# Selective state-space scan block with a gated, weight-quantised feed-forward layer

A Trainium2 kernel in raw Bass, and a series of changes to it. Each change is traced through the code, then its result is given.

The kernel handles four sequences in two groups of two; for each group the engines take 32 scan steps, one for each pair of 16 states and two channel halves. The scalar engine makes the decays and spreads B, GpSimd multiplies the drives, the vector engine scans and weighs, and the tensor engine spreads B and C and sums the output in `ysum`. Two PSUM banks, `work[0]` and `work[1]`, are handed round in the fixed order of `work_tiles()`: the tensor engine fills a tile and increments `full`, the reader increments `read`, and a fill waits until the bank's previous tile has been read. In the first group's loop the feed-forward weights in `wstage` are summed, rounded, clipped and transposed between scan steps, and group 0's feed-forward layer runs in the second group's loop. Every engine follows its own program, and counting semaphores alone order them against each other and against the loads.

## The inputs

The reference program's inputs, by name, type and shape:

~~~text
x: float32 [4, 256, 256]
ctx_1024: float32 [4, 256, 128]
L0_xattn_in_proj_w: float32 [256, 128]
L0_xattn_conv_w: float32 [256, 4]
L0_xattn_conv_b: float32 [256]
L0_xattn_x_proj_w: float32 [40, 256]
L0_xattn_dt_proj_w: float32 [256, 8]
L0_xattn_dt_proj_b: float32 [256]
L0_xattn_A_log: float32 [256, 16]
L0_xattn_D: float32 [256]
L0_ffn_gate_w: float32 [1024, 256]
L0_ffn_gate_b: float32 [1024]
L0_ffn_val_w: float32 [1024, 256]
L0_ffn_val_b: float32 [1024]
L0_ffn_out_w: float32 [256, 1024]
L0_ffn_out_b: float32 [256]
~~~

## The kernel

This version passes the check below.

~~~python
from contextlib import ExitStack
import concourse.bass as bass
from concourse import mybir
F32 = mybir.dt.float32
BF16 = mybir.dt.bfloat16
I32 = mybir.dt.int32
ALU = mybir.AluOpType
ACT = mybir.ActivationFunctionType
AX = mybir.AxisListType
P = 128
B, L, DM, DI = 4, 256, 128, 256
G, BG = 2, 2
EH, LB = DI // P, L // P
NS, DR, TAPS = 16, 8, 4
GT = BG * LB
W = BG * L
HID = 4 * DI
HT = HID // P
BANK = 512
CH = HID // BANK
MAGIC = 12582912.0
RSQRT_SEED = float(0x5F3759DF)
EPS = 1e-5
FLOOR = 1e-5
QMAX = 127.0
NDR = 3
NST = 3
NWS = 4
UNITS = NS * EH
CROW = P
BIAS_AT = (20, 21, 25, 26, 30, 31)
SPLIT = 96
def work_tiles():
    order = ["ctx0", "conv0", "conv1", "xproj", "dtw", "xc00", "xc01", "proj0", "pre00", "pre01",
             "ctx1", "xc10", "xc11", "z0", "z1", "z2", "z3", "proj1", "pre10", "pre11", "wsum"]
    order += [f"w{m}{k}" for m in "gvo" for k in range(4)]
    for g in range(G):
        order += [f"acol{g}", f"q{g}0", f"q{g}1"]
        order += [f"gate{g}{t}{c}" for t in range(GT) for c in range(CH)]
        order += [f"val{g}{t}{c}" for t in range(GT) for c in range(CH)]
        for t in range(GT):
            order += [f"gt{g}{t}{k}" for k in range(CH)] + [f"out{g}{t}"]
    return {name: (i % 2, i // 2) for i, name in enumerate(order)}
def block_program(nc, x, ctx, in_proj_w, conv_w, conv_b, x_proj_w, dt_proj_w, dt_proj_b, A_log, D,
                  gate_w, gate_b, val_w, val_b, out_w, out_b, out):
    TILE = work_tiles()
    stack = ExitStack()
    with stack:
        def sb(name, shape, dt=F32):
            return stack.enter_context(nc.sbuf_tensor(name, shape, dt))
        def pb(name, shape, dt=F32):
            return stack.enter_context(nc.psum_tensor(name, shape, dt))
        def sem(name):
            return stack.enter_context(nc.semaphore(name))
        ident = sb("ident", [P, P])
        ones = sb("ones", [P, P])
        pick = sb("pick", [CROW, 2 * NS], BF16)
        sel = sb("sel", [CROW, 2 * NS, P], BF16)
        ctx_in = sb("ctx_in", [P, B * LB, DM])
        x_in = sb("x_in", [P, B * LB, DI])
        inproj = sb("inproj", [P, EH, DM])
        convw = sb("convw", [P, EH, TAPS])
        convb = sb("convb", [P, EH])
        xproj = sb("xproj", [DR + 2 * NS, DI])
        dtw = sb("dtw", [P, EH, DR])
        dtb = sb("dtb", [P, EH])
        alog = sb("alog", [P, EH, NS])
        dskip = sb("dskip", [P, EH])
        wstage = sb("wstage", [P, 3, HT * DI])
        gw = wstage[:, 0].rearrange("p (t d) -> p t d", t=HT)
        vw = wstage[:, 1].rearrange("p (t d) -> p t d", t=HT)
        ow = wstage[:, 2].rearrange("p (t h) -> p t h", t=EH)
        gbias = sb("gbias", [SPLIT, HID])
        vbias = sb("vbias", [SPLIT, HID])
        obias = sb("obias", [P, DI])
        wtap = sb("wtap", [P, TAPS, EH, DM])
        wtapT = sb("wtapT", [P, TAPS, EH, P])
        ctxT = sb("ctxT", [P, G, BG, L + TAPS - 1])
        xpM = sb("xpM", [P, EH, CROW])
        dtwT = sb("dtwT", [DR, EH, P])
        u = sb("u", [P, G, EH, W])
        proj = sb("proj", [CROW, W])
        split_hi = sb("split_hi", [CROW, W], BF16)
        split_mid = sb("split_mid", [CROW, W], BF16)
        cparts = sb("cparts", [CROW, G, W], BF16)
        bsb = sb("bsb", [P, 2, W])
        pre = sb("pre", [P, 2, W])
        mag = sb("mag", [P, 2, W])
        lnw = sb("lnw", [P, 2, W])
        delta = sb("delta", [P, G, EH, W])
        du = sb("du", [P, G, EH, W])
        aneg = sb("aneg", [P, EH, NS])
        skip = sb("skip", [P, G, EH, W])
        drive = sb("drive", [P, NDR, EH, W])
        state = sb("state", [P, NST, W])
        wstate = sb("wstate", [P, NWS, W])
        stats = sb("stats", [P, B * LB, 6])
        mv = sb("mv", [P, B * LB, 2])
        nv = sb("nv", [P, 4, B * LB])
        xhat = sb("xhat", [P, B * LB, DI])
        szT = sb("szT", [P, G, GT, DI])
        wabs = sb("wabs", [P, 4])
        wgam = sb("wgam", [P, 4])
        wrec = sb("wrec", [P, 4])
        junk = xhat[:].rearrange("p t d -> p (t d)")
        gwT = sb("gwT", [P, 2, HID], BF16)
        vwT = sb("vwT", [P, 2, HID], BF16)
        owT = sb("owT", [P, HT, DI], BF16)
        grow = sb("grow", [SPLIT, HID], BF16)
        vrow = sb("vrow", [SPLIT, HID], BF16)
        bpart = wtapT[:].rearrange("p k h e -> p (k h e)").bitcast(BF16)[0:SPLIT].rearrange("p (m n) -> p m n", m=2)
        x1 = xhat[:, 0:GT]
        hn = xhat[:, GT:2 * GT]
        x1b = ctx_in[:].rearrange("p c d -> p (c d)").rearrange("p (t d) -> p t d", t=GT)
        gam = sb("gam", [P, 8, GT])
        ahi = sb("ahi", [P, 2, GT], BF16)
        apart = sb("apart", [P, GT, SPLIT])
        acol = sb("acol", [SPLIT, W], BF16)
        qT = sb("qT", [P, 2, W], BF16)
        gv = wstage[:, 0:2].rearrange("p a b -> p (a b)").rearrange("p (t h) -> p t h", t=GT)
        gT = sb("gT", [P, 2, HT, P], BF16)
        fin = wtap[:].rearrange("p k h e -> p (k h e)").rearrange("p (t d) -> p t d", t=GT)
        work = [pb(f"work{i}", [P, BANK]) for i in range(2)]
        decay = [pb(f"decay{i}", [P, BANK]) for i in range(2)]
        bwide = pb("bwide", [P, BANK])
        cwide = pb("cwide", [P, BANK])
        ysum = pb("ysum", [P, GT, DI])
        s_first, s_small = sem("in_proj_and_taps_loaded"), sem("small_inputs_loaded")
        s_ctx = [sem(f"ctx_loaded{g}") for g in range(G)]
        s_x = [sem(f"x_loaded{g}") for g in range(G)]
        s_w, s_bias = sem("weights_loaded"), sem("biases_loaded")
        s_out = sem("out_stored")
        s_pool, s_dve, s_act = sem("pool_chain"), sem("dve_chain"), sem("act_chain")
        s_ident, s_const = sem("ident_ready"), sem("constants_ready")
        full = [sem(f"work_full{i}") for i in range(2)]
        read = [sem(f"work_read{i}") for i in range(2)]
        s_wtap = sem("wtap_ready")
        s_xhat = sem("xhat_ready")
        s_cparts = sem("cparts_ready")
        s_expln = sem("exp_and_ln_ready")
        s_du = sem("du_ready")
        s_skip = sem("skip_ready")
        s_decay = sem("decay_ready")
        s_forget = sem("first_decays_zero")
        s_sel = sem("selector_ready")
        s_bwide, s_bsb = sem("bwide_ready"), sem("bsb_ready")
        s_drive = sem("drive_ready")
        s_scan = sem("scan_done")
        s_cwide = sem("cwide_ready")
        s_wst = sem("wstate_ready")
        s_ysum = sem("ysum_steps")
        s_gated = sem("ysum_read")
        s_wabs, s_wrec, s_wmag, s_wclip = (sem(n) for n in ("wabs_ready", "wrec_ready", "wmag_ready", "wclip_ready"))
        s_bpool, s_bact = sem("bias_pool_steps"), sem("bias_act_steps")
        s_x1, s_x1b = sem("x1_ready"), sem("x1b_ready")
        s_apart, s_q, s_deq = sem("apart_ready"), sem("q_ready"), sem("dequant_ready")
        s_gq = sem("gq_ready")
        s_fin = sem("fin_ready")
        block = stack.enter_context(nc.Block())
        def wait_full(eng, name):
            bank, k = TILE[name]
            eng.wait_ge(full[bank], k + 1)
            return work[bank]
        def release(ins, name):
            ins.then_inc(read[TILE[name][0]], 1)
        def wait_read(eng, name):
            bank, k = TILE[name]
            eng.wait_ge(read[bank], k + 1)
        @block.sync
        def _(sp):
            ctx_v = ctx.rearrange("b (c p) d -> p (b c) d", p=P)
            x_v = x.rearrange("b (c p) d -> p (b c) d", p=P)
            for g in range(G):
                sp.dma_start(ctx_in[:, g * GT:(g + 1) * GT], ctx_v[:, g * GT:(g + 1) * GT]).then_inc(s_ctx[g], 16)
            for g in range(G):
                sp.dma_start(x_in[:, g * GT:(g + 1) * GT], x_v[:, g * GT:(g + 1) * GT]).then_inc(s_x[g], 16)
            sp.wait_ge(s_small, 16 * 6)
            sp.dma_start(gw, gate_w.rearrange("(t p) d -> p t d", p=P)).then_inc(s_w, 16)
            sp.dma_start(vw, val_w.rearrange("(t p) d -> p t d", p=P)).then_inc(s_w, 16)
            sp.dma_start(ow, out_w.rearrange("(t p) d -> p t d", p=P)).then_inc(s_w, 16)
            row = lambda v, n: v.rearrange("(a n) -> a n", a=1).to_broadcast([n, v.shape[0]])
            sp.dma_start(gbias[:], row(gate_b, SPLIT)).then_inc(s_bias, 16)
            sp.dma_start(vbias[:], row(val_b, SPLIT)).then_inc(s_bias, 16)
            sp.dma_start(obias[:], row(out_b, P)).then_inc(s_bias, 16)
            out_v = out.rearrange("b (c p) d -> p (b c) d", p=P)
            for k in range(G * GT):
                sp.wait_ge(s_fin, k + 1)
                sp.dma_start(out_v[:, k], fin[:, k % GT]).then_inc(s_out, 16)
            sp.wait_ge(s_out, 16 * G * GT)
        @block.gpsimd
        def _(pool):
            done = [0]
            def link(ins):
                done[0] += 1
                ins.then_inc(s_pool, 1)
                pool.wait_ge(s_pool, done[0])
            link(nc.gpsimd.memset(ident[:], 0.0))
            nc.gpsimd.affine_select(out=ident[:], in_=ident[:], compare_op=ALU.not_equal, fill=1.0, base=0,
                                    pattern=[[-1, P]], channel_multiplier=1).then_inc(s_ident, 1)
            nc.gpsimd.memset(xpM[:], 0.0)
            nc.gpsimd.memset(ctxT[:, :, :, 0:TAPS - 1], 0.0)
            link(nc.gpsimd.memset(pick[:], 0.0))
            for j in range(1, 4):
                link(nc.gpsimd.affine_select(out=pick[:], in_=pick[:], compare_op=ALU.not_equal, fill=1.0,
                                             base=-32 * j, pattern=[[-1, 2 * NS]], channel_multiplier=1))
            nc.gpsimd.memset(ones[:], 1.0)
            nc.gpsimd.memset(apart[:], 0.0)
            nc.gpsimd.memset(cparts[:], 0.0).then_inc(s_const, 1)
            def skip_terms(g):
                for eh in range(EH):
                    wait_read(pool, f"xc{g}{eh}")
                    nc.gpsimd.tensor_scalar(skip[:, g, eh], u[:, g, eh], dskip[:, eh:eh + 1], 1.0,
                                            ALU.mult, ALU.mult).then_inc(s_skip, 1)
            pool.wait_ge(s_small, 16 * 6)
            skip_terms(0)
            def scan_drive(m):
                if m % NS == 0:
                    pool.wait_ge(s_du, EH * (m // NS + 1))
                pool.wait_ge(s_bsb, m + 1)
                if m >= NDR:
                    pool.wait_ge(s_scan, EH * (m - NDR + 1))
                nc.gpsimd.tensor_tensor(drive[:, m % NDR], du[:, m // NS],
                                        bsb[:, m % 2].unsqueeze(1).to_broadcast([P, EH, W]),
                                        ALU.mult).then_inc(s_drive, 1)
            def scale_biases():
                pool.wait_ge(s_bias, 48)
                pool.wait_ge(s_wrec, 1)
                for m, v in enumerate((gbias, vbias)):
                    nc.gpsimd.tensor_scalar(v[:], v[:], wrec[0:SPLIT, m:m + 1], 1.0,
                                            ALU.mult, ALU.mult).then_inc(s_bpool, 1)
            def bias_rest(k):
                for m, v in enumerate((gbias, vbias)):
                    pool.wait_ge(s_bact, 2 * k + m + 1)
                    nc.gpsimd.tensor_tensor(v[:], v[:], bpart[:, m], ALU.subtract).then_inc(s_bpool, 1)
            def residual(g):
                pool.wait_ge(s_x1, g + 1)
                if g:
                    pool.wait_ge(s_fin, GT * g)
                for t in range(GT):
                    last = nc.gpsimd.tensor_tensor(x1b[:, t], x1[:, t], obias[:], ALU.add)
                last.then_inc(s_x1b, 1)
            for g in range(G):
                for n in range(NS):
                    scan_drive(g * NS + n)
                    if g == 0 and n == 4:
                        skip_terms(1)
                    if g == 0 and n == 8:
                        scale_biases()
                    if g == 0 and n == 12:
                        bias_rest(0)
                    if g == 0 and n == 14:
                        bias_rest(1)
                    if g == 1 and n == 2:
                        residual(0)
            residual(1)
        @block.scalar
        def _(act):
            done = [0]
            def link(ins):
                done[0] += 1
                ins.then_inc(s_act, 1)
                act.wait_ge(s_act, done[0])
            act.dma_start(inproj[:], in_proj_w.rearrange("(h p) d -> p h d", p=P)).then_inc(s_first, 16)
            act.dma_start(convw[:], conv_w.rearrange("(h p) k -> p h k", p=P)).then_inc(s_first, 16)
            for dst, src in ((xproj, x_proj_w),
                             (dtw, dt_proj_w.rearrange("(h p) k -> p h k", p=P)),
                             (convb, conv_b.rearrange("(h p) -> p h", p=P)),
                             (dtb, dt_proj_b.rearrange("(h p) -> p h", p=P)),
                             (alog, A_log.rearrange("(h p) k -> p h k", p=P)),
                             (dskip, D.rearrange("(h p) -> p h", p=P))):
                with nc.allow_non_contiguous_dma(reason="a few hundred numbers"):
                    act.dma_start(dst[:], src).then_inc(s_small, 16)
            for k in range(2):
                t = wait_full(act, f"conv{k}")
                release(nc.scalar.activation(wtapT[:, 2 * k:2 * k + 2].rearrange("p k h e -> p (k h e)"), t[:],
                                             ACT.Copy), f"conv{k}")
            act.wait_ge(s_const, 1)
            nc.scalar.activation(sel[:], pick[:].unsqueeze(2).to_broadcast([CROW, 2 * NS, P]),
                                 ACT.Copy).then_inc(s_sel, 1)
            t = wait_full(act, "xproj")
            v = t[:, 0:EH * 64].rearrange("p (h k) -> p h k", h=EH)
            for j in range(1, 4):
                nc.scalar.activation(xpM[:, :, 32 * j:32 * j + 2 * NS], v[:, :, DR:DR + 2 * NS], ACT.Copy)
            release(nc.scalar.activation(xpM[:, :, 0:DR], v[:, :, 0:DR], ACT.Copy), "xproj")
            t = wait_full(act, "dtw")
            release(nc.scalar.activation(dtwT[:], t[0:DR, 0:EH * P].rearrange("p (h e) -> p h e", h=EH), ACT.Copy), "dtw")
            def channels(g):
                for eh in range(EH):
                    t = wait_full(act, f"xc{g}{eh}")
                    release(nc.scalar.activation(u[:, g, eh], t[:], ACT.Silu, bias=convb[:, eh:eh + 1]), f"xc{g}{eh}")
            def projections(g):
                t = wait_full(act, f"proj{g}")
                if g:
                    act.wait_ge(s_cparts, g)
                release(nc.scalar.activation(proj[:], t[0:CROW, :], ACT.Copy), f"proj{g}")
            def pre_delta(g, eh):
                t = wait_full(act, f"pre{g}{eh}")
                if g:
                    act.wait_ge(s_du, EH * (g - 1) + eh + 1)
                nc.scalar.activation(mag[:, eh], t[:], ACT.Abs, bias=dtb[:, eh:eh + 1])
                release(nc.scalar.activation(pre[:, eh], t[:], ACT.Identity, bias=dtb[:, eh:eh + 1]), f"pre{g}{eh}")
            def exp_ln(g, eh):
                wait_read(act, f"pre{g}{eh}")
                link(nc.scalar.activation(mag[:, eh], mag[:, eh], ACT.Exp, scale=-1.0))
                nc.scalar.activation(lnw[:, eh], mag[:, eh], ACT.Ln, bias=1.0).then_inc(s_expln, 1)
            def spread_b(m):
                act.wait_ge(s_bwide, m + 1)
                if m >= 2:
                    act.wait_ge(s_drive, m - 1)
                nc.scalar.activation(bsb[:, m % 2], bwide[:], ACT.Copy).then_inc(s_bsb, 1)
            def gates(k):
                t = wait_full(act, f"z{k}")
                g, b = divmod(k, BG)
                release(nc.scalar.activation(szT[:, g, b * LB:(b + 1) * LB].rearrange("p c e -> p (c e)"), t[:],
                                             ACT.Silu), f"z{k}")
            def decays(i):
                g, j = divmod(i, UNITS)
                n, eh = divmod(j, EH)
                if j < EH:
                    act.wait_ge(s_du, EH * g + eh + 1)
                if i == 0:
                    act.wait_ge(s_forget, 1)
                if i >= 2:
                    act.wait_ge(s_scan, i - 1)
                v = decay[i % 2][:].rearrange("p (b l) -> p b l", b=BG)
                d = delta[:, g, eh].rearrange("p (b l) -> p b l", b=BG)
                nc.scalar.activation(v[:, :, 1:L], d[:, :, 1:L], ACT.Exp,
                                     scale=aneg[:, eh, n:n + 1]).then_inc(s_decay, 1)
            def weight_sum(m):
                if m == 0:
                    act.wait_ge(s_w, 48)
                else:
                    act.wait_ge(s_wabs, m)
                nc.scalar.activation(junk, (gw, vw, ow)[m].rearrange("p a b -> p (a b)"), ACT.Abs,
                                     accum_out=wabs[:, m:m + 1]).then_inc(s_wabs, 1)
            def weight_round(m):
                act.wait_ge(s_wrec, 1)
                v = (gw, vw, ow)[m].rearrange("p a b -> p (a b)")
                nc.scalar.activation(v, v, ACT.Copy, bias=MAGIC, scale=wrec[:, m:m + 1]).then_inc(s_wmag, 1)
            def weight_rows(m, k):
                name = f"w{'gvo'[m]}{k}"
                t = wait_full(act, name)
                if m < 2:
                    dst = (gwT, vwT)[m][:, k // 2, (k % 2) * BANK:(k % 2 + 1) * BANK]
                else:
                    dst = owT[:, 2 * k:2 * k + 2].rearrange("p h d -> p (h d)")
                release(nc.scalar.activation(dst, t[:], ACT.Copy, bias=-MAGIC), name)
            def bias_part(k, m):
                v, rows = ((gbias, grow), (vbias, vrow))[m]
                act.wait_ge(s_bpool, 2 * k + m + 1)
                r = slice(32 * k, 32 * k + 32)
                last = nc.scalar.activation(rows[r], v[r], ACT.Copy)
                if k < 2:
                    last = nc.scalar.activation(bpart[:, m], v[:], ACT.Copy)
                last.then_inc(s_bact, 1)
            def ffn_columns(g):
                name = f"acol{g}"
                t = wait_full(act, name)
                release(nc.scalar.activation(acol[:], t[0:SPLIT, :], ACT.Copy), name)
                for k in range(2):
                    t = wait_full(act, f"q{g}{k}")
                    release(nc.scalar.activation(qT[:, :, k * 2 * P:(k + 1) * 2 * P],
                                                 t[:].rearrange("p (d t) -> p d t", d=2), ACT.Copy, bias=-MAGIC),
                            f"q{g}{k}")
            def ffn_silu(g, t, c):
                name = f"gate{g}{t}{c}"
                bank = wait_full(act, name)
                if t == 0 and c == 0:
                    act.wait_ge(s_deq, g + 1)
                release(nc.scalar.activation(gv[:, t, c * BANK:(c + 1) * BANK], bank[:], ACT.Silu,
                                             scale=gam[:, 2, t:t + 1]), name)
            def ffn_hidden(g, step):
                t, k = divmod(step, 3)
                if k == CH:
                    return
                name = f"gt{g}{t}{k}"
                bank = wait_full(act, name)
                release(nc.scalar.activation(gT[:, t % 2, 4 * k:4 * k + 4].rearrange("p h t -> p (h t)"), bank[:],
                                             ACT.Copy, bias=-MAGIC), name)
            act.wait_ge(s_small, 16 * 6)
            channels(0)
            projections(0)
            pre_delta(0, 0)
            pre_delta(0, 1)
            nc.scalar.preload_act_table_set("natural_log_exp_and_others")
            link(nc.scalar.activation(aneg[:], alog[:], ACT.Exp))
            link(nc.scalar.activation(aneg[:], aneg[:], ACT.Copy, scale=-1.0))
            exp_ln(0, 0)
            exp_ln(0, 1)
            spread_b(0)
            spread_b(1)
            for j in range(UNITS):
                decays(j)
                if j == 1:
                    channels(1)
                    for k in range(B):
                        gates(k)
                    spread_b(2)
                if j % EH == 0 and j:
                    spread_b(j // EH + 2)
                if j == 6:
                    projections(1)
                if j == 8:
                    pre_delta(1, 0)
                if j == 9:
                    exp_ln(1, 0)
                if j == 10:
                    pre_delta(1, 1)
                if j == 11:
                    exp_ln(1, 1)
                if j in (4, 5, 7):
                    weight_sum(min(j - 4, 2))
                if j in (15, 16, 17):
                    weight_round(j - 15)
                if 20 <= j < 32:
                    weight_rows((j - 20) // 4, (j - 20) % 4)
                if j in BIAS_AT:
                    bias_part(*divmod(BIAS_AT.index(j), 2))
            for j in range(UNITS):
                decays(UNITS + j)
                if j % EH == 0 and UNITS + j < 2 * UNITS - 2 * EH:
                    spread_b((UNITS + j) // EH + 2)
                if j == 2:
                    ffn_columns(0)
                if j == 6:
                    for k in range(GT * CH):
                        ffn_silu(0, k // CH, k % CH)
                if 17 <= j < 29:
                    ffn_hidden(0, j - 17)
            ffn_columns(1)
            for k in range(GT * CH):
                ffn_silu(1, k // CH, k % CH)
            for k in range(12):
                ffn_hidden(1, k)
        @block.vector
        def _(dve):
            done = [0]
            def link(ins):
                done[0] += 1
                ins.then_inc(s_dve, 1)
                dve.wait_ge(s_dve, done[0])
            def rsqrt(out_, var, k):
                ve, y, a = nv[:, 0, 0:k], out_, nv[:, 2, 0:k]
                link(nc.vector.tensor_scalar(ve, var, EPS, None, ALU.add))
                link(nc.vector.tensor_scalar(nv[:, 3, 0:k].bitcast(I32), ve.bitcast(I32), 1, None,
                                             ALU.logical_shift_right))
                link(nc.vector.tensor_scalar(y.bitcast(I32), nv[:, 3, 0:k].bitcast(I32), -1.0, RSQRT_SEED,
                                             ALU.mult, ALU.add))
                link(nc.vector.tensor_scalar(ve, ve, -0.5, None, ALU.mult))
                for _ in range(3):
                    link(nc.vector.tensor_tensor(a, y, y, ALU.mult))
                    link(nc.vector.tensor_tensor(a, a, ve, ALU.mult))
                    link(nc.vector.scalar_tensor_tensor(y, a, 1.5, y, ALU.add, ALU.mult))
            def normalise(dst, src, tiles):
                for t in range(tiles):
                    last = nc.vector.bn_stats(stats[:, t], src[:, t])
                link(last)
                for t in range(tiles):
                    last = nc.vector.bn_aggr(mv[:, t], stats[:, t])
                link(last)
                rsqrt(nv[:, 1, 0:tiles], mv[:, 0:tiles, 1], tiles)
                for t in range(tiles):
                    last = nc.vector.tensor_scalar(dst[:, t], src[:, t], mv[:, t, 0:1], nv[:, 1, t:t + 1],
                                                   ALU.subtract, ALU.mult)
                return last
            for t in decay:
                last = nc.vector.memset(t[:].rearrange("p (b l) -> p b l", b=BG)[:, :, 0:1], 0.0)
            last.then_inc(s_forget, 1)
            dve.wait_ge(s_first, 32)
            for k in range(TAPS):
                for eh in range(EH):
                    nc.vector.tensor_scalar(wtap[:, k, eh], inproj[:, eh], convw[:, eh, k:k + 1], None,
                                            ALU.mult).then_inc(s_wtap, 1)
            def context(g):
                t = wait_full(dve, f"ctx{g}")
                release(nc.vector.tensor_copy(ctxT[:, g, :, TAPS - 1:],
                                              t[:].rearrange("p (b l) -> p b l", b=BG)), f"ctx{g}")
            context(0)
            for g in range(G):
                dve.wait_ge(s_x[g], 16)
            normalise(xhat, x_in, B * LB).then_inc(s_xhat, 1)
            def split_c(g):
                wait_read(dve, f"proj{g}")
                dve.wait_ge(s_const, 1)
                link(nc.vector.tensor_copy(split_hi[:], proj[:]))
                nc.vector.tensor_copy(cparts[32:64, g], split_hi[32:64])
                link(nc.vector.tensor_tensor(proj[64:CROW], proj[64:CROW], split_hi[64:CROW], ALU.subtract))
                link(nc.vector.tensor_copy(split_mid[64:CROW], proj[64:CROW]))
                nc.vector.tensor_copy(cparts[64:96, g], split_mid[64:96])
                link(nc.vector.tensor_tensor(proj[96:CROW], proj[96:CROW], split_mid[96:CROW], ALU.subtract))
                nc.vector.tensor_copy(cparts[96:CROW, g], proj[96:CROW]).then_inc(s_cparts, 1)
            def deltas(g, eh):
                dve.wait_ge(s_expln, EH * g + eh + 1)
                t = du[:, g, eh]
                link(nc.vector.tensor_scalar(t, mag[:, eh], 1.0, -1.0, ALU.add, ALU.add))
                link(nc.vector.tensor_tensor(t, t, mag[:, eh], ALU.subtract))
                link(nc.vector.scalar_tensor_tensor(t, pre[:, eh], 0.0, t, ALU.max, ALU.subtract))
                link(nc.vector.tensor_tensor(delta[:, g, eh], t, lnw[:, eh], ALU.add))
                nc.vector.tensor_tensor(t, delta[:, g, eh], u[:, g, eh], ALU.mult).then_inc(s_du, 1)
            def scan(i):
                dve.wait_ge(s_decay, i + 1)
                dve.wait_ge(s_drive, i // EH + 1)
                if i >= NST:
                    dve.wait_ge(s_wst, i - NST + 1)
                nc.vector.tensor_tensor_scan(state[:, i % NST], decay[i % 2][:], drive[:, i // EH % NDR, i % EH], 0.0,
                                             ALU.mult, ALU.add).then_inc(s_scan, 1)
            def weigh(i):
                dve.wait_ge(s_scan, i + 1)
                dve.wait_ge(s_cwide, i // EH + 1)
                if i >= NWS:
                    dve.wait_ge(s_ysum, i - NWS + 1)
                nc.vector.tensor_tensor(wstate[:, i % NWS], state[:, i % NST], cwide[:],
                                        ALU.mult).then_inc(s_wst, 1)
            def gate_and_add(g):
                dve.wait_ge(s_ysum, UNITS * (g + 1))
                if g:
                    dve.wait_ge(s_x1b, g)
                for b in range(BG):
                    wait_read(dve, f"z{BG * g + b}")
                v = x1.rearrange("p t e -> p (t e)")
                ins = nc.vector.tensor_tensor(v, ysum[:].rearrange("p t e -> p (t e)"),
                                              szT[:, g].rearrange("p t e -> p (t e)"), ALU.mult)
                ins.then_inc(s_gated, 1)
                dve.wait_ge(s_gated, g + 1)
                nc.vector.tensor_tensor(v, v, x_in[:, g * GT:(g + 1) * GT].rearrange("p t e -> p (t e)"),
                                        ALU.add).then_inc(s_x1, 1)
                dve.wait_ge(s_x1, g + 1)
            def weight_scales():
                t = wait_full(dve, "wsum")
                release(nc.vector.tensor_scalar(wgam[:, 0:3], t[:, 0:3], 1.0 / (DI * HID), FLOOR, ALU.mult, ALU.max),
                        "wsum")
                wait_read(dve, "wsum")
                nc.vector.reciprocal(wrec[:, 0:3], wgam[:, 0:3]).then_inc(s_wrec, 1)
            def clip_weights(m):
                dve.wait_ge(s_wmag, m + 1)
                v = wstage[:, m]
                nc.vector.tensor_scalar(v, v, MAGIC + 1.0, MAGIC - 1.0, ALU.min, ALU.max).then_inc(s_wclip, 1)
            def scales(row, src, t0, t1):
                link(nc.vector.tensor_scalar(gam[:, src, t0:t1], gam[:, src, t0:t1], FLOOR, None, ALU.max))
                link(nc.vector.reciprocal(gam[:, row, t0:t1], gam[:, src, t0:t1]))
                link(nc.vector.tensor_scalar(gam[:, row, t0:t1], gam[:, row, t0:t1], QMAX, None, ALU.mult))
            def ffn_input(g):
                if g:
                    wait_read(dve, f"q{g - 1}1")
                link(normalise(hn, x1, GT))
                link(nc.vector.tensor_reduce(gam[:, 0], hn, axis=AX.X, op=ALU.max, apply_absolute_value=True))
                scales(1, 0, 0, GT)
                for m in range(2):
                    last = nc.vector.tensor_scalar(gam[:, 2 + m], gam[:, 0], wgam[:, m:m + 1], 1.0 / QMAX,
                                                   ALU.mult, ALU.mult)
                last.then_inc(s_deq, 1)
                for t in range(GT):
                    nc.vector.tensor_scalar(hn[:, t], hn[:, t], gam[:, 1, t:t + 1], MAGIC,
                                            ALU.mult, ALU.add).then_inc(s_q, 1)
                s, col = gam[:, 1], apart[:].rearrange("p t (j i) -> p t j i", j=3)
                wide = lambda v: v.unsqueeze(2).to_broadcast([P, GT, 3])
                link(nc.vector.tensor_copy(ahi[:, 0], s))
                nc.vector.tensor_copy(col[:, :, :, 0], wide(ahi[:, 0]))
                link(nc.vector.tensor_tensor(gam[:, 4], s, ahi[:, 0], ALU.subtract))
                link(nc.vector.tensor_copy(ahi[:, 1], gam[:, 4]))
                nc.vector.tensor_copy(col[:, :, :, 1], wide(ahi[:, 1]))
                link(nc.vector.tensor_tensor(gam[:, 4], gam[:, 4], ahi[:, 1], ALU.subtract))
                nc.vector.tensor_copy(col[:, :, :, 2], wide(gam[:, 4])).then_inc(s_apart, 1)
            def ffn_value(g, t, c):
                name = f"val{g}{t}{c}"
                bank = wait_full(dve, name)
                wait_read(dve, f"gate{g}{t}{c}")
                v = gv[:, t, c * BANK:(c + 1) * BANK]
                release(nc.vector.scalar_tensor_tensor(v, bank[:], gam[:, 3, t:t + 1], v, ALU.mult, ALU.mult), name)
            def ffn_quantise(g, t):
                wait_read(dve, f"val{g}{t}{CH - 1}")
                link(nc.vector.tensor_reduce(gam[:, 5, t:t + 1], gv[:, t], axis=AX.X, op=ALU.max,
                                             apply_absolute_value=True))
                scales(6, 5, t, t + 1)
                nc.vector.tensor_scalar(gam[:, 7, t:t + 1], gam[:, 5, t:t + 1], wgam[:, 2:3], 1.0 / QMAX,
                                        ALU.mult, ALU.mult)
                nc.vector.tensor_scalar(gv[:, t], gv[:, t], gam[:, 6, t:t + 1], MAGIC,
                                        ALU.mult, ALU.add).then_inc(s_gq, 1)
            def ffn_output(g, t):
                name = f"out{g}{t}"
                bank = wait_full(dve, name)
                dve.wait_ge(s_x1b, g + 1)
                if g:
                    dve.wait_ge(s_out, 16 * (GT * (g - 1) + GT))
                ins = nc.vector.scalar_tensor_tensor(fin[:, t], bank[:, 0:DI], gam[:, 7, t:t + 1], x1b[:, t],
                                                     ALU.mult, ALU.add)
                ins.then_inc(s_fin, 1)
                dve.wait_ge(s_fin, g * GT + t + 1)
                release(nc.vector.tensor_copy(nv[:, 0, 0:1], nv[:, 0, 0:1]), name)
            split_c(0)
            deltas(0, 0)
            deltas(0, 1)
            context(1)
            for j in range(UNITS):
                scan(j)
                if j:
                    weigh(j - 1)
                if j == 8:
                    split_c(1)
                if j in (11, 13):
                    deltas(1, (j - 11) // 2)
                if j == 12:
                    weight_scales()
                if j in (17, 19, 21):
                    clip_weights((j - 17) // 2)
            weigh(UNITS - 1)
            for j in range(UNITS):
                scan(UNITS + j)
                if j:
                    weigh(UNITS + j - 1)
                if j == 0:
                    gate_and_add(0)
                    ffn_input(0)
                if 9 <= j < 17:
                    t, c = divmod(j - 9, CH)
                    ffn_value(0, t, c)
                    if c == CH - 1:
                        ffn_quantise(0, t)
                if j >= 20 and j % 3 == 2:
                    ffn_output(0, (j - 20) // 3)
            weigh(2 * UNITS - 1)
            gate_and_add(1)
            ffn_input(1)
            for t in range(GT):
                for c in range(CH):
                    ffn_value(1, t, c)
                ffn_quantise(1, t)
            for t in range(GT):
                ffn_output(1, t)
        @block.tensor
        def _(pe):
            def work_tile(name):
                bank, k = TILE[name]
                if k:
                    pe.wait_ge(read[bank], k)
                return work[bank]
            def fill(ins, name):
                ins.then_inc(full[TILE[name][0]], 1)
            def turn(dst, src, **flags):
                return nc.tensor.matmul(dst, lhsT=src, rhs=ident[0:src.shape[0], 0:src.shape[0]], start=True,
                                        stop=True, is_transpose=True, **flags)
            def context(g):
                name = f"ctx{g}"
                t = work_tile(name)
                pe.wait_ge(s_ctx[g], 16)
                for k in range(GT):
                    last = turn(t[:, k * P:(k + 1) * P], ctx_in[:, g * GT + k])
                fill(last, name)
            pe.wait_ge(s_ident, 1)
            context(0)
            for k in range(TAPS):
                name = f"conv{k // 2}"
                if k % 2 == 0:
                    t = work_tile(name)
                for eh in range(EH):
                    pe.wait_ge(s_wtap, EH * k + eh + 1)
                    o = ((k % 2) * EH + eh) * P
                    last = turn(t[:, o:o + P], wtap[:, k, eh])
                if k % 2:
                    fill(last, name)
            pe.wait_ge(s_small, 16 * 6)
            t = work_tile("xproj")
            for eh in range(EH):
                last = turn(t[:, eh * 64:eh * 64 + DR + 2 * NS], xproj[:, eh * P:(eh + 1) * P])
            fill(last, "xproj")
            t = work_tile("dtw")
            for eh in range(EH):
                last = turn(t[0:DR, eh * P:(eh + 1) * P], dtw[:, eh])
            fill(last, "dtw")
            def convolve(g):
                if g == 0:
                    pe.wait_ge(s_const, 1)
                    wait_read(pe, "conv1")
                wait_read(pe, f"ctx{g}")
                for eh in range(EH):
                    name = f"xc{g}{eh}"
                    t = work_tile(name)
                    for k in range(TAPS):
                        last = nc.tensor.matmul(t[:], lhsT=wtapT[:, k, eh], rhs=ctxT[:, g, :, k:k + L],
                                                start=k == 0, stop=k == TAPS - 1)
                    fill(last, name)
            def project(g):
                name = f"proj{g}"
                t = work_tile(name)
                if g == 0:
                    wait_read(pe, "xproj")
                for eh in range(EH):
                    wait_read(pe, f"xc{g}{eh}")
                    last = nc.tensor.matmul(t[0:CROW, :], lhsT=xpM[:, eh], rhs=u[:, g, eh], start=eh == 0,
                                            stop=eh == EH - 1)
                fill(last, name)
            def pre_delta(g, eh):
                name = f"pre{g}{eh}"
                t = work_tile(name)
                wait_read(pe, f"proj{g}")
                if g == 0:
                    wait_read(pe, "dtw")
                fill(nc.tensor.matmul(t[:], lhsT=dtwT[:, eh], rhs=proj[0:DR], start=True, stop=True), name)
            def gates(k):
                name = f"z{k}"
                t = work_tile(name)
                pe.wait_ge(s_xhat, 1)
                for sb_ in range(LB):
                    for lb in range(LB):
                        o = lb * DI + sb_ * P
                        last = turn(t[:, o:o + P], xhat[:, k * LB + sb_, lb * P:(lb + 1) * P])
                fill(last, name)
            def add_to_y(src, g, eh, start):
                for k in range(GT):
                    last = nc.tensor.matmul(ysum[:, k, eh * P:(eh + 1) * P], lhsT=src[:, k * P:(k + 1) * P],
                                            rhs=ident[:], start=start and k % LB == 0, stop=True,
                                            is_transpose=True, skip_group_check=True)
                return last
            def skips(g):
                if g:
                    pe.wait_ge(s_gated, g)
                for eh in range(EH):
                    pe.wait_ge(s_skip, EH * g + eh + 1)
                    add_to_y(skip[:, g, eh], g, eh, eh == 0)
            def spread_b(m):
                if m % NS == 0:
                    pe.wait_ge(s_cparts, m // NS + 1)
                if m == 0:
                    pe.wait_ge(s_sel, 1)
                if m:
                    pe.wait_ge(s_bsb, m)
                nc.tensor.matmul(bwide[:], lhsT=sel[:, m % NS], rhs=cparts[:, m // NS], start=True,
                                 stop=True).then_inc(s_bwide, 1)
            def spread_c(m):
                if m:
                    pe.wait_ge(s_wst, EH * m)
                nc.tensor.matmul(cwide[:], lhsT=sel[:, NS + m % NS], rhs=cparts[:, m // NS], start=True,
                                 stop=True).then_inc(s_cwide, 1)
            def sum_step(i):
                g, j = divmod(i, UNITS)
                pe.wait_ge(s_wst, i + 1)
                add_to_y(wstate[:, i % NWS], g, j % EH, False).then_inc(s_ysum, 1)
            def scan_step(i):
                m = i // EH
                if i % EH == 0 and m + 2 < G * NS:
                    spread_b(m + 2)
                if i % EH == 0 and m:
                    spread_c(m)
                if i == UNITS + 1:
                    skips(1)
                if i:
                    sum_step(i - 1)
            def weight_sum():
                t = work_tile("wsum")
                pe.wait_ge(s_wabs, 3)
                fill(nc.tensor.matmul(t[:, 0:3], lhsT=ones[:], rhs=wabs[:, 0:3], start=True, stop=True), "wsum")
            def weight_rows(m, k):
                name = f"w{'gvo'[m]}{k}"
                t = work_tile(name)
                pe.wait_ge(s_wclip, m + 1)
                for b in range(4):
                    if m < 2:
                        src = (gw, vw)[m][:, (k % 2) * 4 + b, (k // 2) * P:(k // 2 + 1) * P]
                    else:
                        src = ow[:, b % 2, (2 * k + b // 2) * P:(2 * k + b // 2 + 1) * P]
                    last = turn(t[:, b * P:(b + 1) * P], src)
                fill(last, name)
            def ffn_columns(g):
                name = f"acol{g}"
                t = work_tile(name)
                pe.wait_ge(s_apart, g + 1)
                for k in range(GT):
                    last = turn(t[0:SPLIT, k * P:(k + 1) * P], apart[:, k])
                fill(last, name)
                for h in range(2):
                    name = f"q{g}{h}"
                    t = work_tile(name)
                    pe.wait_ge(s_q, GT * g + 2 * h + 2)
                    for d in range(2):
                        for k in range(2):
                            o = (d * 2 + k) * P
                            last = turn(t[:, o:o + P], hn[:, 2 * h + k, d * P:(d + 1) * P])
                    fill(last, name)
            def ffn_product(g, t, c, kind):
                name = f"{kind}{g}{t}{c}"
                bank = work_tile(name)
                if t == 0 and c == 0 and kind == "gate":
                    wait_read(pe, f"q{g}1")
                    wait_read(pe, "wv3")
                    pe.wait_ge(s_bact, 6)
                wT, rows = (gwT, grow) if kind == "gate" else (vwT, vrow)
                cols = slice(c * BANK, (c + 1) * BANK)
                for d in range(2):
                    nc.tensor.matmul(bank[:], lhsT=qT[:, d, t * P:(t + 1) * P], rhs=wT[:, d, cols],
                                     start=d == 0, stop=False)
                fill(nc.tensor.matmul(bank[:], lhsT=acol[:, t * P:(t + 1) * P], rhs=rows[:, cols],
                                      start=False, stop=True), name)
            def ffn_hidden(g, t, k):
                name = f"gt{g}{t}{k}"
                bank = work_tile(name)
                pe.wait_ge(s_gq, GT * g + t + 1)
                for h in range(4):
                    last = turn(bank[:, h * P:(h + 1) * P], gv[:, t, (4 * k + h) * P:(4 * k + h + 1) * P])
                fill(last, name)
            def ffn_output(g, t):
                name = f"out{g}{t}"
                bank = work_tile(name)
                wait_read(pe, f"gt{g}{t}{CH - 1}")
                for h in range(HT):
                    last = nc.tensor.matmul(bank[:, 0:DI], lhsT=gT[:, t % 2, h], rhs=owT[:, h], start=h == 0,
                                            stop=h == HT - 1)
                fill(last, name)
            def ffn_step(g, j):
                if j == 2:
                    ffn_columns(g)
                if j == 5:
                    ffn_product(g, 0, 0, "gate")
                    ffn_product(g, 0, 1, "gate")
                if j == 6:
                    for k in range(2, GT * CH):
                        ffn_product(g, k // CH, k % CH, "gate")
                if 8 <= j < 16:
                    ffn_product(g, (j - 8) // CH, j % CH, "val")
                if 16 <= j < 28:
                    t, k = divmod(j - 16, 3)
                    if k < 2:
                        ffn_hidden(g, t, k)
                    else:
                        ffn_output(g, t)
            convolve(0)
            project(0)
            pre_delta(0, 0)
            pre_delta(0, 1)
            context(1)
            spread_b(0)
            spread_c(0)
            spread_b(1)
            convolve(1)
            for k in range(B):
                gates(k)
            skips(0)
            for j in range(UNITS):
                scan_step(j)
                if j == 4:
                    project(1)
                if j in (6, 7):
                    pre_delta(1, j - 6)
                if j == 9:
                    weight_sum()
                if 19 <= j < 31:
                    weight_rows((j - 19) // 4, (j - 19) % 4)
            for j in range(UNITS):
                scan_step(UNITS + j)
                ffn_step(0, j)
            sum_step(2 * UNITS - 1)
            for j in range(2, UNITS):
                ffn_step(1, j)
_INS = ["x", "ctx_1024", "L0_xattn_in_proj_w", "L0_xattn_conv_w", "L0_xattn_conv_b", "L0_xattn_x_proj_w",
        "L0_xattn_dt_proj_w", "L0_xattn_dt_proj_b", "L0_xattn_A_log", "L0_xattn_D", "L0_ffn_gate_w",
        "L0_ffn_gate_b", "L0_ffn_val_w", "L0_ffn_val_b", "L0_ffn_out_w", "L0_ffn_out_b"]
def kernel(**inputs):
    import numpy as np
    import concourse.bacc as bacc
    from concourse.bass_utils import run_bass_kernel_spmd
    nc = bacc.Bacc("TRN2", target_bir_lowering=False, num_devices=1)
    arrays, args = {}, []
    for name in _INS:
        a = np.ascontiguousarray(inputs[name])
        arrays[f"in_{name}"] = a
        args.append(nc.dram_tensor(f"in_{name}", a.shape, mybir.dt.from_np(a.dtype), kind="ExternalInput").ap())
    args.append(nc.dram_tensor("out_0", (B, L, DI), F32, kind="ExternalOutput").ap())
    block_program(nc, *args)
    r = run_bass_kernel_spmd(nc, [arrays], core_ids=[0])
    return r.results[0]["out_0"]
~~~

## The check

Each version is built for the chip and then run in the instruction-level simulator with its race detector on. The run must end, and the outputs must be finite and agree with the reference within bounds. A version can fail by a data race (a PSUM bank conflict among them), a semaphore race, a deadlock, NaN or inf, wrong values, a read of memory that it has not written, or a refusal by the build. The simulator fills memory that was never written with NaN and refuses most reads of bytes that still belong to an earlier tile.

## Change 1, to the kernel above

~~~diff
--- before.py
+++ after.py
@@ -222,6 +222,11 @@
                 nc.gpsimd.tensor_tensor(drive[:, m % NDR], du[:, m // NS],
                                         bsb[:, m % 2].unsqueeze(1).to_broadcast([P, EH, W]),
                                         ALU.mult).then_inc(s_drive, 1)
+            def clip_weights():
+                for m, w in enumerate((gw, vw, ow)):
+                    pool.wait_ge(s_wmag, m + 1)
+                    v = w.rearrange("p a b -> p (a b)")
+                    nc.gpsimd.tensor_scalar(v, v, MAGIC + 1.0, MAGIC - 1.0, ALU.min, ALU.max).then_inc(s_wclip, 1)
             def scale_biases():
                 pool.wait_ge(s_bias, 48)
                 pool.wait_ge(s_wrec, 1)
@@ -246,6 +251,8 @@
                         skip_terms(1)
                     if g == 0 and n == 8:
                         scale_biases()
+                    if g == 0 and n == 9:
+                        clip_weights()
                     if g == 0 and n == 12:
                         bias_rest(0)
                     if g == 0 and n == 14:
@@ -270,13 +277,13 @@
                              (dskip, D.rearrange("(h p) -> p h", p=P))):
                 with nc.allow_non_contiguous_dma(reason="a few hundred numbers"):
                     act.dma_start(dst[:], src).then_inc(s_small, 16)
+            act.wait_ge(s_const, 1)
+            nc.scalar.activation(sel[:], pick[:].unsqueeze(2).to_broadcast([CROW, 2 * NS, P]),
+                                 ACT.Copy).then_inc(s_sel, 1)
             for k in range(2):
                 t = wait_full(act, f"conv{k}")
                 release(nc.scalar.activation(wtapT[:, 2 * k:2 * k + 2].rearrange("p k h e -> p (k h e)"), t[:],
                                              ACT.Copy), f"conv{k}")
-            act.wait_ge(s_const, 1)
-            nc.scalar.activation(sel[:], pick[:].unsqueeze(2).to_broadcast([CROW, 2 * NS, P]),
-                                 ACT.Copy).then_inc(s_sel, 1)
             t = wait_full(act, "xproj")
             v = t[:, 0:EH * 64].rearrange("p (h k) -> p h k", h=EH)
             for j in range(1, 4):
@@ -412,8 +419,8 @@
                     weight_sum(min(j - 4, 2))
                 if j in (15, 16, 17):
                     weight_round(j - 15)
-                if 20 <= j < 32:
-                    weight_rows((j - 20) // 4, (j - 20) % 4)
+                if 19 <= j < 31:
+                    weight_rows((j - 19) // 4, (j - 19) % 4)
                 if j in BIAS_AT:
                     bias_part(*divmod(BIAS_AT.index(j), 2))
             for j in range(UNITS):
@@ -531,10 +538,6 @@
                         "wsum")
                 wait_read(dve, "wsum")
                 nc.vector.reciprocal(wrec[:, 0:3], wgam[:, 0:3]).then_inc(s_wrec, 1)
-            def clip_weights(m):
-                dve.wait_ge(s_wmag, m + 1)
-                v = wstage[:, m]
-                nc.vector.tensor_scalar(v, v, MAGIC + 1.0, MAGIC - 1.0, ALU.min, ALU.max).then_inc(s_wclip, 1)
             def scales(row, src, t0, t1):
                 link(nc.vector.tensor_scalar(gam[:, src, t0:t1], gam[:, src, t0:t1], FLOOR, None, ALU.max))
                 link(nc.vector.reciprocal(gam[:, row, t0:t1], gam[:, src, t0:t1]))
@@ -601,8 +604,6 @@
                     deltas(1, (j - 11) // 2)
                 if j == 12:
                     weight_scales()
-                if j in (17, 19, 21):
-                    clip_weights((j - 17) // 2)
             weigh(UNITS - 1)
             for j in range(UNITS):
                 scan(UNITS + j)
@@ -842,8 +843,8 @@
                     pre_delta(1, j - 6)
                 if j == 9:
                     weight_sum()
-                if 19 <= j < 31:
-                    weight_rows((j - 19) // 4, (j - 19) % 4)
+                if 17 <= j < 29:
+                    weight_rows((j - 17) // 4, (j - 17) % 4)
             for j in range(UNITS):
                 scan_step(UNITS + j)
                 ffn_step(0, j)
~~~

The change moves `clip_weights` from the vector engine to GpSimd after `scan_drive(9)`, fills `sel` earlier, and starts `weight_rows` earlier on the scalar and tensor engines. Two things are to be checked: whether `s_wmag` can reach 3 with no `drive` beyond that call's place, and whether the tensor engine's `weight_rows` can wait on `s_wclip` and `read` without blocking the steps that supply them.

GpSimd calls `clip_weights()` after `scan_drive(9)`, with ten drives issued. The third `s_wmag` increment comes at the scalar engine's step 17. Before it, `decays(17)` needs `scan(15)` and so `s_drive` 8; `spread_b(10)` needs `s_drive` 9; `s_wrec` comes after `scan(12)`, which needs 7. Ten drives cover all three, so `s_wmag` reaches 3.

The tensor engine's first `weight_rows`, at step 17, needs `read[1]` 10, given by `pre11` at scalar step 10, and `s_wclip` 1, which needs the rounding of step 15. The second needs `read[0]` 11, given by `wsum`. From the third on, a fill at step j needs the release that the scalar engine makes at its step j. Of the tensor engine's work, that scalar step waits at most for `scan_step(j)`, printed before the fill, and for a tile filled at step j - 2, so no circle forms.

The Trainium skill's "GPSIMD Engine Reference" says a GpSimd instruction completes once all eight cores are done, and each core takes instructions in order. `s_wclip` at m + 1 therefore means that part m is clipped.

Verdict: it passes the check.

Result: the version passed the check.

## Change 2, to the kernel above

~~~diff
--- before.py
+++ after.py
@@ -174,7 +174,6 @@
                 sp.dma_start(ctx_in[:, g * GT:(g + 1) * GT], ctx_v[:, g * GT:(g + 1) * GT]).then_inc(s_ctx[g], 16)
             for g in range(G):
                 sp.dma_start(x_in[:, g * GT:(g + 1) * GT], x_v[:, g * GT:(g + 1) * GT]).then_inc(s_x[g], 16)
-            sp.wait_ge(s_small, 16 * 6)
             sp.dma_start(gw, gate_w.rearrange("(t p) d -> p t d", p=P)).then_inc(s_w, 16)
             sp.dma_start(vw, val_w.rearrange("(t p) d -> p t d", p=P)).then_inc(s_w, 16)
             sp.dma_start(ow, out_w.rearrange("(t p) d -> p t d", p=P)).then_inc(s_w, 16)
~~~

The change removes the sync engine's wait on `s_small`, so the weight and bias loads may start before the small inputs have arrived. Two things are to be checked: whether every first access to `wstage`, `gbias`, `vbias` and `obias` is ordered after its load by `s_w` or `s_bias`, and whether each engine that reads the small inputs is ordered after `s_small` on its own.

The three weight loads raise `s_w` to 48, and the scalar engine's `weight_sum(0)`, the first access to `wstage`, follows `act.wait_ge(s_w, 48)`. By the Trainium skill's "DMA: Bandwidth & Descriptors", a count of 16 from each load means its data has landed, so 48 covers all three. The later users are chained by `s_wmag` and `s_wclip`. The bias loads raise `s_bias` to 48; `scale_biases` waits for that before it touches `gbias` and `vbias`, and `residual` reads `obias` later on the same GpSimd program. The scalar engine's `bias_part` follows `s_bpool`. This place holds at whatever time the loads start.

Six small loads raise `s_small` to 96. The tensor engine has `pe.wait_ge(s_small, 16 * 6)` before its transposes of `xproj` and `dtw`. The scalar engine has its own before `channels(0)`, ahead of `convb`, `dtb` and `alog`. GpSimd has one before `skip_terms(0)`, ahead of `dskip`. The vector engine reads `inproj` and `convw` after `dve.wait_ge(s_first, 32)`. Each reader keeps its own order, so both places hold.

Verdict: it passes the check.

Result: the version passed the check.

## Change 3, on top of change 1

~~~diff
--- before.py
+++ after.py
@@ -174,7 +174,6 @@
                 sp.dma_start(ctx_in[:, g * GT:(g + 1) * GT], ctx_v[:, g * GT:(g + 1) * GT]).then_inc(s_ctx[g], 16)
             for g in range(G):
                 sp.dma_start(x_in[:, g * GT:(g + 1) * GT], x_v[:, g * GT:(g + 1) * GT]).then_inc(s_x[g], 16)
-            sp.wait_ge(s_small, 16 * 6)
             sp.dma_start(gw, gate_w.rearrange("(t p) d -> p t d", p=P)).then_inc(s_w, 16)
             sp.dma_start(vw, val_w.rearrange("(t p) d -> p t d", p=P)).then_inc(s_w, 16)
             sp.dma_start(ow, out_w.rearrange("(t p) d -> p t d", p=P)).then_inc(s_w, 16)
@@ -206,13 +205,12 @@
             nc.gpsimd.memset(ones[:], 1.0)
             nc.gpsimd.memset(apart[:], 0.0)
             nc.gpsimd.memset(cparts[:], 0.0).then_inc(s_const, 1)
-            def skip_terms(g):
+            pool.wait_ge(s_small, 16 * 6)
+            for g in range(G):
                 for eh in range(EH):
                     wait_read(pool, f"xc{g}{eh}")
                     nc.gpsimd.tensor_scalar(skip[:, g, eh], u[:, g, eh], dskip[:, eh:eh + 1], 1.0,
                                             ALU.mult, ALU.mult).then_inc(s_skip, 1)
-            pool.wait_ge(s_small, 16 * 6)
-            skip_terms(0)
             def scan_drive(m):
                 if m % NS == 0:
                     pool.wait_ge(s_du, EH * (m // NS + 1))
@@ -247,8 +245,6 @@
             for g in range(G):
                 for n in range(NS):
                     scan_drive(g * NS + n)
-                    if g == 0 and n == 4:
-                        skip_terms(1)
                     if g == 0 and n == 8:
                         scale_biases()
                     if g == 0 and n == 9:
@@ -398,13 +394,12 @@
             spread_b(1)
             for j in range(UNITS):
                 decays(j)
-                if j == 1:
+                if j % EH == 0:
+                    spread_b(j // EH + 2)
+                if j == 2:
                     channels(1)
                     for k in range(B):
                         gates(k)
-                    spread_b(2)
-                if j % EH == 0 and j:
-                    spread_b(j // EH + 2)
                 if j == 6:
                     projections(1)
                 if j == 8:
@@ -427,13 +422,13 @@
                 decays(UNITS + j)
                 if j % EH == 0 and UNITS + j < 2 * UNITS - 2 * EH:
                     spread_b((UNITS + j) // EH + 2)
-                if j == 2:
+                if j == 4:
                     ffn_columns(0)
-                if j == 6:
+                if j == 7:
                     for k in range(GT * CH):
                         ffn_silu(0, k // CH, k % CH)
-                if 17 <= j < 29:
-                    ffn_hidden(0, j - 17)
+                if j >= 20:
+                    ffn_hidden(0, j - 20)
             ffn_columns(1)
             for k in range(GT * CH):
                 ffn_silu(1, k // CH, k % CH)
@@ -612,14 +607,15 @@
                 if j == 0:
                     gate_and_add(0)
                     ffn_input(0)
-                if 9 <= j < 17:
-                    t, c = divmod(j - 9, CH)
+                if 13 <= j < 21:
+                    t, c = divmod(j - 13, CH)
                     ffn_value(0, t, c)
                     if c == CH - 1:
                         ffn_quantise(0, t)
-                if j >= 20 and j % 3 == 2:
-                    ffn_output(0, (j - 20) // 3)
+                if j >= 24 and (j - 24) % 3 == 0:
+                    ffn_output(0, (j - 24) // 3)
             weigh(2 * UNITS - 1)
+            ffn_output(0, 3)
             gate_and_add(1)
             ffn_input(1)
             for t in range(GT):
@@ -809,16 +805,12 @@
             def ffn_step(g, j):
                 if j == 2:
                     ffn_columns(g)
-                if j == 5:
-                    ffn_product(g, 0, 0, "gate")
-                    ffn_product(g, 0, 1, "gate")
-                if j == 6:
-                    for k in range(2, GT * CH):
-                        ffn_product(g, k // CH, k % CH, "gate")
-                if 8 <= j < 16:
-                    ffn_product(g, (j - 8) // CH, j % CH, "val")
-                if 16 <= j < 28:
-                    t, k = divmod(j - 16, 3)
+                if 4 <= j < 20:
+                    kind = "gate" if j < 12 else "val"
+                    t, c = divmod((j - 4) % 8, CH)
+                    ffn_product(g, t, c, kind)
+                if j >= 20:
+                    t, k = divmod(j - 20, 3)
                     if k < 2:
                         ffn_hidden(g, t, k)
                     else:
~~~

The change drops the sync engine's `s_small` wait, computes both groups' `skip` before the first `scan_drive`, moves `channels(1)` after `spread_b(2)`, and reschedules group 0's feed-forward steps. Two things are to be checked: whether the waits among `channels(1)`, `skip`, `s_drive` and `spread_b(2)` form no cycle, and whether all engines take the `work` tiles in an order that lets `full` and `read` advance.

At `j == 0` the scalar engine now runs `decays(0)` and then `spread_b(2)`; `channels(1)` waits until `j == 2`. `spread_b(2)` opens with `act.wait_ge(s_bwide, m + 1)` and needs 3. The tensor engine's `spread_b(0)` and `spread_b(1)` give 2. Its third lies in `scan_step(0)`, behind `convolve(1)`, the four `gates` and `skips(0)`.

`gates(0)` takes `z0`, whose `work_tile` wait needs `read[1]` at 6. `conv0`, `xproj`, `xc00`, `proj0` and `pre01` give 5; the sixth is the release of `xc10` in `channels(1)`, behind the stopped `spread_b(2)`. The circle closes. GpSimd also waits for `xc10` in its second `skip` pass, so `s_drive` stays 0 and `scan(0)` needs 1.

The tile order holds a second circle. At `j == 7` of the second loop the scalar engine takes all eight gate tiles, but the fifth is filled after `scan_step(40)`, whose `spread_c(20)` needs `weigh(39)`, behind `scan(40)`, and so `decays(40)` of scalar step 8. The stop in the first loop comes before it.

Verdict: it deadlocks.

Result: the version deadlocked.

~~~text
DeadlockException: Deadlock detected!
simulate(): machine quiescent with 8 timeline(s) still parked — deadlock:
  Core 0: ACT waits for PE, PE waits for ACT.
  Core 0: ACT is stuck at I-295 (EventSemaphore, just before kernel.py:313): bwide_ready (Sem127) is 2 and must be >= 3. PE I-1764 (Matmult, kernel.py:724) would add 1, but comes 28 instructions after I-1730, where PE is stuck; 29 more instructions would add to it.
  Core 0: PE is stuck at I-1730 (EventSemaphore, just before kernel.py:637): work_read1 (Sem117) is 5 and must be >= 6. ACT I-305 (Activation, kernel.py:293) would add 1, but comes 7 instructions after I-295, where ACT is stuck; 41 more instructions would add to it.
[cut]
~~~

## Change 4, to the kernel above

~~~diff
--- before.py
+++ after.py
@@ -531,10 +531,6 @@
                         "wsum")
                 wait_read(dve, "wsum")
                 nc.vector.reciprocal(wrec[:, 0:3], wgam[:, 0:3]).then_inc(s_wrec, 1)
-            def clip_weights(m):
-                dve.wait_ge(s_wmag, m + 1)
-                v = wstage[:, m]
-                nc.vector.tensor_scalar(v, v, MAGIC + 1.0, MAGIC - 1.0, ALU.min, ALU.max).then_inc(s_wclip, 1)
             def scales(row, src, t0, t1):
                 link(nc.vector.tensor_scalar(gam[:, src, t0:t1], gam[:, src, t0:t1], FLOOR, None, ALU.max))
                 link(nc.vector.reciprocal(gam[:, row, t0:t1], gam[:, src, t0:t1]))
@@ -601,8 +597,6 @@
                     deltas(1, (j - 11) // 2)
                 if j == 12:
                     weight_scales()
-                if j in (17, 19, 21):
-                    clip_weights((j - 17) // 2)
             weigh(UNITS - 1)
             for j in range(UNITS):
                 scan(UNITS + j)
~~~

The change deletes the vector engine's `clip_weights` function and its three calls in the first scan loop. Two things are to be checked: whether `s_wclip` reaches the counts that the tensor engine's `weight_rows` waits for, and whether `gw`, `vw` and `ow` lie between `MAGIC - 1.0` and `MAGIC + 1.0` when they are transposed.

`s_wclip` was raised by `.then_inc(s_wclip, 1)` in the deleted `clip_weights`; `pe.wait_ge(s_wclip, m + 1)` stays in the tensor engine's `weight_rows`. At `j == 19`, `work_tile("wg0")` passes, since `pre11` brought `read[1]` to 10. The next line needs `s_wclip` 1 and the count is 0, so the tensor engine stops there.

Its `scan_step(20)`, which holds `spread_b(12)`, is not reached, and `s_bwide` stays 12. The scalar engine issues `decays(20)` and then needs 13 in its own `spread_b(12)`. `s_decay` stays 21 while `scan(21)` needs 22; `s_bsb` stays 12 while `scan_drive(12)` needs 13. `s_fin` stays 0, and the sync engine waits for 1.

At the second place, `weight_round` writes `wstage` with `ACT.Copy, bias=MAGIC, scale=wrec[:, m:m + 1]`, which rounds and does not limit. An entry that rounds to 2 or more stays outside `MAGIC + 1.0`. That is a second fault, but each transpose of `wstage` lies behind the wait on `s_wclip`, so the stop is met first.

Verdict: it deadlocks.

Result: the version deadlocked.

~~~text
DeadlockException: Deadlock detected!
simulate(): machine quiescent with 25 timeline(s) still parked — deadlock:
  Core 0: PE is stuck at I-1907 (Matmult, kernel.py:634): wclip_ready (Sem138) is 0 and must be >= 1. Nothing found on this core adds to it.
  Core 0: PL is stu
~~~
